# A change to a kernel

A Trainium2 kernel in raw Bass. Each change is traced through the code before it is run; then its result is given, and at the end why.

## The inputs

From the reference program:

~~~python
kernel_name = 'mk_gnn_resnorm_d4_gnn_r8_260f5a'
~~~

The reference program's inputs, by name, type and shape:

~~~text
x: float32 [1250, 512]
src: int32 [21250]
dst: int32 [21250]
edge_attr_4: float32 [21250, 4]
edge_attr_8: float32 [21250, 8]
L0_gnn_W_gat: float32 [512, 512]
L0_gnn_att_src: float32 [8, 64]
L0_gnn_att_dst: float32 [8, 64]
L0_gnn_gat_bias: float32 [512]
L0_gnn_bn_gamma: float32 [512]
L0_gnn_bn_beta: float32 [512]
L0_gnn_W_skip: float32 [512, 512]
L0_gnn_b_skip: float32 [512]
L1_gnn_W_up0: float32 [128, 128]
L1_gnn_W_up1: float32 [128, 128]
L1_gnn_W_mlp1: float32 [8, 64]
L1_gnn_W_mlp2: float32 [64, 64]
L1_gnn_W_mlp3: float32 [64, 64]
L1_gnn_W_mlp4: float32 [64, 512]
L1_gnn_W_out0: float32 [256, 128]
L1_gnn_W_out1: float32 [256, 128]
L2_gnn_W: float32 [512, 512]
L2_gnn_a: float32 [1024, 1]
L2_gnn_base_w: float32 [512, 512]
L2_gnn_spline_w: float32 [512, 512, 8]
L3_gnn_w: float32 [512, 1024]
~~~

## The kernel

This version passes the check below. Parts that the changes do not touch are left out, as marked.

~~~python
import numpy as np
import concourse.bass as bass
from concourse import mybir
from contextlib import ExitStack
N, D, E = 1250, 512, 21250
H, C = 8, 64
MUL, HID = 128, 64
NP, NB = 125, 10
KT = D // 128
EC = E // NP
GT = 4
GS = GT * 128
G = (E + NB * (GS - 1)) // GS
G += G % 2
RW = 16
R_DL, R_SRCF, R_SRCI, R_Y, R_F = 0, 1, 2, 4, 8
# ... lines 17 to 40 left out
NDG = G // 2
DGB = 4
# ... lines 43 to 48 left out
assert E // (EXACT + 1) <= MAXBIG
assert NB % WR == 0 and G % 4 == 0
HB = NB // 2
assert E + NDB * 127 <= NT * 128 and G % 4 == 0
assert NP * NB == N and NP * EC == E and ROUNDS * SB == EC and ROUNDS % 2 == 1
class Chain:
    def __init__(self, eng, sem):
        self.eng, self.sem, self.n, self.i, self.per, self.at = eng, sem, 0, None, 0, 0
    def link(self, ins):
        ins.then_inc(self.sem, 1)
        self.at += 1
        if self.i is None:
# ... lines 61 to 64 left out
    def trail(self, ins):
        ins.then_inc(self.sem, 1)
        self.at += 1
        self.eng.wait_ge(self.sem, (0 if self.i is None else self.i * self.per) + (self.n + self.at - 1))
    def enter(self, i, per):
        self.i, self.per, self.at = i, per, 0
    def leave(self, times):
        assert self.at == self.per, (self.at, self.per)
        self.n += times * self.per
        self.i, self.at = None, 0
def build(nc, a, out):
# ... lines 76 to 83 left out
    with ctx:
# ... lines 85 to 88 left out
        def sem(name):
            return ctx.enter_context(nc.semaphore(name))
# ... lines 91 to 95 left out
        h3_rows = dram("h3_rows", (G // 2, 128, GS))
# ... lines 97 to 115 left out
        ident = sb("ident", [128, 128])
# ... lines 117 to 136 left out
        def at(off, shape, dt=f32):
            size = int(np.prod(shape[1:]))
            words = size if dt in (f32, f32r, i32, u32) else (size + 1) // 2
            assert off + words <= ARENA
            v = arena[:shape[0], off:off + words]
            if dt != f32:
                v = v.bitcast(dt)
            if len(shape) == 3:
                v = v.rearrange("p (a b) -> p a b", a=shape[1])
            if len(shape) == 4:
                v = v.rearrange("p (a b c) -> p a b c", a=shape[1], b=shape[2])
            return v
        PS = ctx.enter_context(nc.psum_tensor("PS", [128, 8, 512], f32))
# ... lines 150 to 164 left out
        assert o[0] <= 12000
# ... lines 166 to 170 left out
        h_sb = at(23120, [NP, NB, D])
# ... lines 172 to 184 left out
        uv = sb("uv", [NP, NB, 2 * H])
# ... lines 186 to 205 left out
        rec_sb = at(9300, [128, NDG, 2 * GT * RW])
        cnt_ev = at(28300, [NP, 3, HALF], u16)
        nomask = at(13000, [NP, NB, N], bf16)
        as_b = at(1020, [NP, 2, N])
        junk = at(3580, [NP, 2, N], bf16)
        uvrow_sb = at(28300, [2 * H, N])
        UV = at(0, [NP, 2, 2, N])
        wt = at(5000, [NP, WR, N])
        OT = at(13000, [128, KT, N])
        hs = at(19300, [NP, NB, 3 * C])
        rrow = at(21400, [128, N])
        drow = at(28300, [128, N])
        dcol = sb("dcol", [NP, 2, NB])
# ... lines 219 to 224 stand in the diff
        bst1 = sb("bst1", [128, KT, 5, 6])
        mv1 = sb("mv1", [128, KT, 2])
        scl1 = sb("scl1", [128, KT])
        shf1 = sb("shf1", [128, KT])
        acc = at(0, [128, NDB * 256])
        ring = at(10240, [128, 2 * GT, D])
        xT1 = at(14336, [128, KT, N])
        xup_st = at(19500, [NP, 2, D])
        prod = at(14336, [128, 4, 8 * MUL])
        sel4 = at(18944, [128, 4, 4 * DB])
        eq4 = at(22700, [128, 2, 4 * DB])
        h3 = at(23530, [128, 2, GS])
# ... lines 237 to 289 left out
        s_cntt_ps = sem("s_cntt_ps")
        s_cols_cp = sem("s_cols_cp")
        s_cols_ps = sem("s_cols_ps")
        s_const0 = sem("s_const0")
        s_consts = sem("s_consts")
        s_cslot_ok = sem("s_cslot_ok")
        s_dst_in = sem("s_dst_in")
        s_den_io = sem("s_den_io")
        s_den_ps = sem("s_den_ps")
        s_dve_chain = sem("s_dve_chain")
        s_e2_ok = sem("s_e2_ok")
        s_e_ok = sem("s_e_ok")
# ... lines 302 to 307 stand in the diff
        s_gelu_ok = sem("s_gelu_ok")
        s_gidx_ok = sem("s_gidx_ok")
        s_gld_in0 = sem("s_gld_in0")
        s_gld_in1 = sem("s_gld_in1")
        s_gsum_ok = sem("s_gsum_ok")
        s_h3_in0 = sem("s_h3_in0")
        s_h3_in1 = sem("s_h3_in1")
        s_gc_ps = sem("s_gc_ps")
        s_h3_out0 = sem("s_h3_out0")
        s_h3_out1 = sem("s_h3_out1")
        s_h_cp = sem("s_h_cp")
        s_h_ps = sem("s_h_ps")
        s_head_free = sem("s_head_free")
        s_hid_ok = sem("s_hid_ok")
        s_hs_ok = sem("s_hs_ok")
# ... lines 323 to 328 left out
        s_mlp_done = sem("s_mlp_done")
# ... lines 330 to 379 left out
        s_uv2_in = sem("s_uv2_in")
# ... lines 381 to 384 left out
        s_uv_ok = sem("s_uv_ok")
        s_uvrow_ok = sem("s_uvrow_ok")
        s_uvt2_ps = sem("s_uvt2_ps")
# ... lines 388 to 410 left out
        s_y2_cp = sem("s_y2_cp")
        s_y3_cp = sem("s_y3_cp")
        s_y3_ps = sem("s_y3_ps")
        s_z_cp = sem("s_z_cp")
        s_zlo_ok = sem("s_zlo_ok")
        s_big_ok = sem("s_big_ok")
        s_big_ps = sem("s_big_ps")
        s_cntrow_out = sem("s_cntrow_out")
        s_zrow_out = sem("s_zrow_out")
        s_bigrow_in = sem("s_bigrow_in")
        s_z_ps = sem("s_z_ps")
        s_gath = [sem(f"s_gath{k}") for k in range(2 * GT)]
# ... lines 423 to 428 stand in the diff
        def fresh(m):
            return m % 2 == 1 and m + 1 < NM
        def products_in_order():
            yield from ((1, s) for s in range(4))
            for m in range(NM + 1):
                if m < NM:
                    yield from ((2, 2 * m + e) for e in (0, 0, 1, 1))
                if fresh(m):
                    yield from ((1, 2 * m + 2 + s) for s in range(4))
                if m >= 1:
                    yield from ((3, 2 * m - 2 + e) for e in (0, 0, 1, 1))
        def silus_in_order():
            yield from ((1, 0), (1, 1))
            for m in range(NM + 1):
                if m < NM:
                    yield 2, m
                if fresh(m):
                    yield 1, m + 1
                if m >= 1:
                    yield 3, m - 1
                if fresh(m):
# ... lines 450 to 455 stand in the diff
            return w.rearrange("(k p) n -> p k n", p=128)
        DEN_IO = 96 * (H // 2 - 1)
        def y2_bank(half, b):
            return (b + 6 + 5 * half) % 8
        def bass_row(v, p):
            return v.rearrange("(a n) -> a n", a=1).to_broadcast([p, v.shape[0]])
        @block.sync
        def _(sp):
            sp.dma_start(dsti, a["dst"].rearrange("(p e) -> p e", p=NP)).then_inc(s_dst_in, 16)
            sp.dma_start(srci, a["src"].rearrange("(p e) -> p e", p=NP)).then_inc(s_rec_in, 16)
            sp.dma_start(a4, a["edge_attr_4"].rearrange("(p e) k -> p e k", p=NP)).then_inc(s_rec_in, 16)
            sp.dma_start(a8, a["edge_attr_8"].rearrange("(p e) k -> p e k", p=NP)).then_inc(s_rec_in, 16)
            sp.dma_start(x_sb[:, HB:, :], a["x"].rearrange("(b p) n -> p b n", p=NP)[:, HB:, :]).then_inc(s_x_in1, 16)
            sp.wait_ge(s_wdiag_zero, 1)
            for q, name in enumerate(("L0_gnn_att_src", "L0_gnn_att_dst")):
                for h in range(H):
                    p0 = (h % 2) * C
                    sp.dma_start(att_d[p0:p0 + C, h // 2, q * H + h:q * H + h + 1], a[name][h:h + 1, :].rearrange("h c -> c h"))\
# ... lines 474 to 484 left out
                sp.dma_start(w_m2[q * HID:(q + 1) * HID, q * HID:(q + 1) * HID], a["L1_gnn_W_mlp2"]).then_inc(s_small_in, 16)
                sp.dma_start(w_m3[q * HID:(q + 1) * HID, q * HID:(q + 1) * HID], a["L1_gnn_W_mlp3"]).then_inc(s_small_in, 16)
            for q, name in enumerate(("L0_gnn_gat_bias", "L0_gnn_bn_gamma", "L0_gnn_bn_beta")):
                sp.dma_start(bnp[:, q, :], a[name]).then_inc(s_small_in, 16)
            sp.wait_ge(s_rows_cp, 3)
            sp.dma_start(as_rows, rows16).then_inc(s_rows_out, 16)
            sp.wait_ge(s_rows_out, 16)
            sp.wait_ge(s_max_stage, 1)
            def load_row(h):
                sp.dma_start(as_b[:, h % 2, :], as_rows[h:h + 1, :].to_broadcast([NP, N])).then_inc(s_asb_in0, 16)
            def hidden_out(n):
# ... lines 496 to 502 stand in the diff
                hidden_out(n)
            sp.wait_ge(s_uvrow_ok, 1)
            sp.dma_start(uv_rows, uvrow_sb).then_inc(s_rows_out, 16)
            sp.wait_ge(s_rows_out, 32)
            sp.wait_ge(s_uv_free, 2)
            for q in range(2):
                sp.dma_start(UV[:, 1, q, :], uv_rows[1 + q * H:2 + q * H, :].to_broadcast([NP, N])).then_inc(s_uv_in1, 16)
            with sp.Fori(0, H // 2 - 1) as i:
                for par in range(2):
                    sp.wait_ge(s_uv_free, i * 2 + (par + 3))
                    for q in range(2):
                        sp.dma_start(UV[:, par, q, :], uv_rows[bass.ds(i * 2 + (par + 2 + q * H), 1), :].to_broadcast([NP, N]))\
# ... lines 515 to 527 left out
            def load_recs(pair, par):
                sp.dma_start(gld[:, par, :], recs.rearrange("(p i t) k -> i p (t k)", i=NDG, t=TP)
# ... lines 530 to 577 left out
        def _(pool):
            pool.memset(upper[:], 1.0)
            pool.memset(ident[:], 0.0)
# ... lines 581 to 603 left out
            pool.affine_select(out=ident[:], in_=ident[:], compare_op=ALU.not_equal, fill=1.0, base=0,
# ... lines 605 to 614 left out
            for h in range(HROWS + 2, H):
                pool.wait_ge(s_asb_free, h + 1)
                pool.nop(nofuse=True)
                pool.dma_start(as_b[:, h % 2, :], as_rows[h:h + 1, :].to_broadcast([NP, N]))\
                    .then_inc(s_asb_in1 if h == HROWS + 2 else s_asb_in2, 16)
            pool.wait_ge(s_mlp_done, 1)
            pool.memset(hs[:, :, C:2 * C], 1.0).then_inc(s_hs1_ok, 1)
            with pool.Fori(0, H // 2 - 1) as i:
                pool.wait_ge(s_head_free, i * 2 + 4)
                pool.nop(nofuse=True)
                for q in range(2):
                    pool.dma_start(den_rows[bass.ds(i * 2 + q, 1), :], drow[q * C:q * C + 1, :]).then_inc(s_den_io, 16)
# ... lines 627 to 635 left out
                for q in range(2):
                    pool.dma_start(rrow[q * C:(q + 1) * C, :], rec_rows[bass.ds(i * 2 + q, 1), :].to_broadcast([C, N]))\
# ... lines 638 to 650 left out
            pool.dma_start(rrow[0:C, :], rec_rows[H - 2:H - 1, :].to_broadcast([C, N])).then_inc(s_den_io, 16)
# ... lines 652 to 684 left out
        def _(pe):
            t = nc.tensor
            def uv_transposes(src, nr, done, b0):
                for b in range(NB):
                    ins = t.transpose(PS[:nr, b0 + b // 4, (b % 4) * NP:(b % 4 + 1) * NP], src[:, b, 0:nr], ident[:NP, :NP])
# ... lines 690 to 707 left out
            def x_block(b):
# ... lines 709 to 712 left out
                for k in range(KT):
                    ins = t.transpose(PS[:, 4 + b % 2, k * 128:k * 128 + NP], x_sb[:, b, k * 128:(k + 1) * 128], ident[:NP, :NP])
# ... lines 715 to 721 left out
            def quad_rows(w, xt, q, bank, done):
                n0, n1 = q * 512, min(N, (q + 1) * 512)
                for k in range(KT):
                    ins = t.matmul(PS[32 * k:32 * k + 32, bank, 0:n1 - n0], w[:, k, :], xt[:, k, n0:n1], start=True, stop=True,
                                   tile_position=(0, 32 * k))
                ins.then_inc(done, 1)
            def row_part(q):
# ... lines 729 to 731 left out
                n0, n1 = q * 512, min(N, (q + 1) * 512)
                t.matmul(PS[:2 * H, 2 + q % 2, 0:n1 - n0], sel_r[:NP], rows4[:, n0:n1], start=True, stop=True).then_inc(s_rows_ps, 1)
            def w_transposed(c):
                if c >= 2:
                    pe.wait_ge(s_wa_cp, c - 1)
                for k in range(KT):
                    ins = t.transpose(PS[:, 2 + c % 2, k * 128:(k + 1) * 128], w_gat[:, k, c * 128:(c + 1) * 128], ident[:])
# ... lines 739 to 791 left out
            def count_pair(n):
# ... lines 793 to 797 left out
                for e in range(2):
                    for q, (n0, n1) in enumerate(((0, 512), (512, HALF))):
                        ins = t.matmul(PS[:NP, 2 * (n % 3) + q, 0:n1 - n0], oh_dst[:, n % (2 * WP), :, e],
                                       oh_src[:, 2 * (n % WP) + e, n0:n1], start=(e == 0), stop=(e == 1))
# ... lines 802 to 823 left out
            def max_rows(h):
                if h >= 2:
                    pe.wait_ge(s_asb_free, h + 1)
                for q in range(3):
                    n0, n1 = q * 512, min(N, (q + 1) * 512)
                    ins = t.matmul(PS[:NP, 3 * (h % 2) + q, 0:n1 - n0], ident[:2 * H, h:h + 1].to_broadcast([2 * H, NP]), rows16[:, n0:n1],
                                   start=True, stop=True)
                ins.then_inc(s_rows_ps, 1)
            def count_transposes(b, q):
# ... lines 833 to 836 left out
                for j in range(4 * q, min(NB, 4 * q + 4)):
                    o, c = PS[:NP, 6 + u % 2, (j % 4) * NP:(j % 4 + 1) * NP], cnt_f[:, b % 2, j * NP:(j + 1) * NP]
                    if j == b:
                        t.matmul(o, c, ident[:NP, :NP], start=True, stop=False)
                        ins = t.matmul(o, ident[:NP, :NP], ident[:NP, :NP], start=False, stop=True)
                    else:
                        ins = t.transpose(o, c, ident[:NP, :NP])
# ... lines 844 to 856 left out
            def feat_transposes(blk):
                if blk == 0:
                    pe.wait_ge(s_recs_clear, 16 * (NQ + 1))
                else:
                    pe.wait_ge(s_hid_ok, silu_no[1, blk * 2 - 1])
                if blk == 2:
                    pe.wait_ge(s_rec_ld1, 16)
                for d in range(width(blk)):
                    ins = t.transpose(PS[:, 0, d * 128:(d + 1) * 128], rec_sb[:, blk * DGB + d, :], ident[:])
# ... lines 866 to 872 left out
            def layer2(m):
                pe.wait_ge(s_hid_ok, max(silu_no[1, m], silu_no[2, m - 1] if m else 0))
                w = width(m // 2) * 128
                for e in range(2):
                    for q in range(2):
                        r, o = HID * q, HID * (q ^ e)
                        t.matmul(PS[o:o + HID, 4 + e, 0:w], w_m2[r:r + HID, r:r + HID], hid1[r:r + HID, (2 * m + e) % 4, 0:w],
                                 start=True, stop=True, tile_position=(r, o)).then_inc(s_mlp_ps, 1)
            def layer3(m):
                pe.wait_ge(s_hid_ok, max(silu_no[2, m], silu_no[3, m - 1] if m else 0))
                w = width(m // 2) * 128
                for e in range(2):
                    for q in range(2):
# ... lines 886 to 891 stand in the diff
                if m < NM:
                    layer2(m)
                    if m % 2 == 0 and m + 2 < NM:
                        feat_transposes(m // 2 + 1)
                    if fresh(m):
# ... lines 897 to 912 stand in the diff
            def den_columns():
                pe.wait_ge(s_head_free, H + 2)
                for b in range(NB):
                    ins = t.matmul(PS[:NP, 7, b:b + 1], drow[C:C + 1, b * NP:(b + 1) * NP], ones[C:C + 1, 0:1],
                                   start=True, stop=True, tile_position=(C, 0))
                ins.then_inc(s_den_ps, 1)
            def rec_rows():
                pe.wait_ge(s_rrow_ok, H // 2 + 1)
                for b in range(NB):
                    ins = t.matmul(PS[C:2 * C, b // 4, (b % 4) * NP:(b % 4 + 1) * NP],
                                   rcol[:, 1, b:b + 1].to_broadcast([NP, C]), ident[:NP, :NP], start=True, stop=True,
                                   tile_position=(0, C))
                ins.then_inc(s_den_ps, 1)
            def products_of_head(i, par):
                pe.wait_ge(s_hs_ok, i * 2 + (par + 1))
                pe.wait_ge(s_head_free, i * 2 + (par + 1))
                for sblk in range(NB):
                    pe.wait_ge(s_p_ok, i * (2 * NB) + (par * NB + sblk + 1))
                    for q in range(3):
                        n0, n1 = q * 512, min(N, (q + 1) * 512)
                        ins = t.matmul(PS[:, 3 * par + q, 0:n1 - n0], hs[:, sblk, par * C:par * C + 2 * C],
                                       wt[:, sblk % WR, n0:n1], start=(sblk == 0), stop=(sblk == NB - 1))
# ... lines 935 to 940 left out
            def back(b):
# ... lines 942 to 945 left out
                for k in range(KT):
                    ins = t.transpose(PS[:NP, 6 + b % 2, k * 128:(k + 1) * 128], OT[:, k, b * NP:(b + 1) * NP], ident[:])
                ins.then_inc(s_o_ps, 1)
            def x1_transposes(b):
# ... lines 950 to 952 left out
                for k in range(4):
                    src = x_sb[:, b, 0:MUL] if k == 0 else x_sb[:, b, MUL + k - 1:D:3]
                    ins = t.transpose(PS[:, 4 + b % 2, k * 128:k * 128 + NP], src, ident[:NP, :NP])
# ... lines 956 to 966 left out
            def w2_transposed(c):
                if c >= 1:
                    pe.wait_ge(s_wa_cp, KT + c + 1)
                for k in range(KT):
                    ins = t.transpose(PS[:, c % 2, k * 128:(k + 1) * 128], w_l2[:, k, c * 128:(c + 1) * 128], ident[:])
                ins.then_inc(s_wt_ps, 1)
            pe.wait_ge(s_gelu_ok, 1)
            for b in range(NB + 3):
                if b == 5:
                    pe.wait_ge(s_wl2_in, 32)
                    t.transpose(PS[:, 1, 0:2 * KT], a2r[:], ident[:2 * KT, :2 * KT]).then_inc(s_wt_ps, 1)
# ... lines 978 to 1030 left out
            def x2_transposes(b):
# ... lines 1032 to 1034 left out
                for k in range(KT):
                    ins = t.transpose(PS[:, 6 + b % 2, k * 128:k * 128 + NP], x_sb[:, b, k * 128:(k + 1) * 128], ident[:NP, :NP])
                ins.then_inc(s_xt_ps, 1)
            def msg_transposes(b):
                for h in range(2):
                    if b >= 2:
                        pe.wait_ge(s_mt_cp, 2 * (b - 2) + h + 1)
                    for k in range(4):
                        c0 = (4 * b + k) * 256 + h * 128
                        ins = t.transpose(PS[:, 2 * (b % 2) + h, k * 128:(k + 1) * 128], acc[:, c0:c0 + 128], ident[:])
# ... lines 1045 to 1068 left out
            for q in range(3):
                n0, n1 = q * 512, min(N, (q + 1) * 512)
                pe.wait_ge(s_r4_cp, 4 + q)
                t.matmul(PS[:NP, 3 + q, 0:n1 - n0], sel_r[:, 1:2].to_broadcast([128, NP]), rows4b[:, n0:n1], start=True, stop=True)\
# ... lines 1073 to 1076 left out
            def half_rows(hf):
                pe.wait_ge(s_uv2_ok, hf + 1)
                for q in range(2):
                    for j in range(HB):
                        ins = t.matmul(PS[:NP, 4 * hf + 2 * q + j // 4, (j % 4) * NP:(j % 4 + 1) * NP],
                                       uv[:, hf * HB + j, q:q + 1].to_broadcast([NP, NP]), ident[:NP, :NP], start=True, stop=True)
                        if j >= 3:
                            ins.then_inc(s_uvt2_ps, 1)
# ... lines 1085 to 1087 left out
            def agg_part(w, b0, k, c0=0, c1=N):
                for q in range(-(-(c1 - c0) // 512)):
                    n0, n1 = c0 + q * 512, min(c1, c0 + (q + 1) * 512)
                    ins = t.matmul(PS[:, b0 + q, 0:n1 - n0], w, P50[:, k, n0:n1], start=(k == 0), stop=(k == NB - 1))
# ... lines 1092 to 1094 left out
            for hf in range(2):
                pe.wait_ge(s_uv2_in, 6 + 4 * (hf + 1))
# ... lines 1097 to 1102 left out
            def column_sums():
                pe.wait_ge(s_l2_cp, 4)
                pe.wait_ge(s_psum_ok, NB - 1)
                for q in range(3):
                    n0, n1 = q * 512, min(N, (q + 1) * 512)
                    ins = t.matmul(PS[:, 5 + q, 0:n1 - n0], ones[:NP, 0:128], Psum[:, n0:n1], start=True, stop=True)
# ... lines 1109 to 1154 left out
            def x3_transposes(b):
# ... lines 1156 to 1158 left out
                for k in range(KT):
                    ins = t.transpose(PS[:, 1 + b % 2, k * 128:k * 128 + NP], x_sb[:, b, k * 128:(k + 1) * 128], ident[:NP, :NP])
# ... lines 1161 to 1216 left out
        def _(act):
# ... lines 1218 to 1223 left out
            def evac_T(dst, done, copied, banks, n0, layer, then):
                if layer:
                    ln_sqrt(layer, 0)
                for b in range(NB):
                    if layer and b + 1 < NB:
                        ln_sqrt(layer, b + 1)
                    act.wait_ge(done, n0 + b + 1)
                    A(dst[:, :, b * NP:(b + 1) * NP],
                      PS[:, banks[b % 2], :].rearrange("p (k n) -> p k n", k=KT)[:, :, 0:NP], ACT.Copy).then_inc(copied, 1)
# ... lines 1233 to 1236 left out
            def evac_uv(dst, nr, b0, ok, done):
                act.wait_ge(done, 1)
                for q in range(3):
                    n0, n1 = q * 4 * NP, min(N, (q + 1) * 4 * NP)
                    ins = A(dst[:, n0:n1], PS[:nr, b0 + q, 0:n1 - n0], ACT.Copy)
                ins.then_inc(ok, 1)
            def scale_lanes(j):
# ... lines 1244 to 1246 left out
                for n in range(SB):
                    r, e, c = (j % SBUFS) * PR + n // 2, n % 2, j * SB + n
                    ins = A(lane_dl[:, r, :, e], lane_oh[:, r, :, e], ACT.Copy, scale=dl1[:, c:c + 1])
                ins.then_inc(s_lane_cp, 1)
            def gat_out(b):
                act.wait_ge(s_h_ps, b + 1)
                A(h_sb[:, b, :], PS[:NP, 6 + b % 2, :], ACT.Copy).then_inc(s_h_cp, 1)
            def w_transposed(c):
                act.wait_ge(s_wt_ps, c + 1)
                A(wgT[:, c, :], PS[:, 2 + c % 2, :], ACT.Copy).then_inc(s_wa_cp, 1)
            for b in range(NB):
                act.wait_ge(s_xt_ps, b + 1)
                A(xT[:, :, b * NP:(b + 1) * NP],
                  PS[:, 4 + b % 2, :].rearrange("p (k n) -> p k n", k=KT)[:, :, 0:NP], ACT.Copy).then_inc(s_xt_cp, 1)
# ... lines 1261 to 1266 left out
            A(wa[:, :, 0:2 * H], PS[:, 2, 0:KT * 2 * H].rearrange("p (k n) -> p k n", k=KT), ACT.Copy).then_inc(s_wa_cp, 1)
            for b in range(HB, NB - 2):
                gat_out(b)
            def quad_out(q, bank):
                n0, n1 = q * 512, min(N, (q + 1) * 512)
                act.wait_ge(s_r4_ps, q + 1)
                A(rows4[:, n0:n1], PS[:NP, bank, 0:n1 - n0], ACT.Copy).then_inc(s_r4_cp, 1)
            def rows_out(q):
                n0, n1 = q * 512, min(N, (q + 1) * 512)
                act.wait_ge(s_rows_ps, q + 1)
                A(rows16[:, n0:n1], PS[:2 * H, 2 + q % 2, 0:n1 - n0], ACT.Copy).then_inc(s_rows_cp, 1)
# ... lines 1278 to 1291 left out
            def counts_out(n):
# ... lines 1293 to 1296 left out
                A(cnt_ev[:, n % 3, :], psv, ACT.Copy).then_inc(s_cnt_left, 1)
            def skip_out(b):
                act.wait_ge(s_skip_ps, b + 1)
                A(x_sb[:, b, :], PS[:NP, 6 + b % 2, :], ACT.Copy).then_inc(s_skip_cp, 1)
            for n in range(NPAIR):
                counts_out(n)
                if n == 1:
                    act.wait_ge(s_cols_ps, 1)
                    A(sc[:].rearrange("p b n -> p (b n)"), PS[:NP, 6, 0:NB * 2 * H], ACT.Copy).then_inc(s_cols_cp, 1)
# ... lines 1306 to 1308 left out
            def cast_counts(b):
                if b >= 2:
                    act.wait_ge(s_cntt_ps, 3 * (b - 1))
                A(cnt_f[:, b % 2, :], cd[:, b, :], ACT.Copy).then_inc(s_cntf_ok, 1)
            act.wait_ge(s_cnt_flushed, NPAIR)
            cast_counts(0)
            for b in range(NB):
                if b + 1 < NB:
                    cast_counts(b + 1)
                for q in range(3):
                    u, j0, j1 = 3 * b + q, 4 * q, min(NB, 4 * q + 4)
                    act.wait_ge(s_cntt_ps, u + 1)
                    A(cnt_s[:, j0:j1, b * NP:(b + 1) * NP],
                      PS[:NP, 6 + u % 2, 0:(j1 - j0) * NP].rearrange("p (j n) -> p j n", n=NP), ACT.Copy).then_inc(s_cnts_cp, 1)
# ... lines 1323 to 1325 left out
            act.dma_start(rec_sb[:, 0:2 * DGB, :], recs_by_lane[:, 0:2 * DGB, :]).then_inc(s_recs_clear, 16)
            act.dma_start(rec_sb[:, 2 * DGB:, :], recs_by_lane[:, 2 * DGB:, :]).then_inc(s_rec_ld1, 16)
            sc0 = 8.0 ** -0.5
            sc1 = SILU2 * float(HID) ** -0.5
            def feat_in(blk):
                act.wait_ge(s_ft_ps, blk + 1)
                if blk >= 2:
                    act.wait_ge(s_mlp_ps, mm_no[1, (blk - 2) * 4 + 3])
                w = width(blk) * 128
                A(fT[:, blk % 2, 0:w], PS[:, 0, 0:w], ACT.Copy).then_inc(s_ft_cp, 1)
            def silu1(m):
                w, s = width(m // 2) * 128, 2 * m % 4
                act.wait_ge(s_mlp_ps, max(mm_no[1, 2 * m + 1], mm_no[2, 2 * m - 3] if m >= 2 else 0))
                A(hid1[:, s:s + 2, 0:w], PS[:, s:s + 2, 0:w], ACT.Silu, scale=sc0).then_inc(s_hid_ok, 1)
            def silu2(m):
                w = width(m // 2) * 128
                act.wait_ge(s_mlp_ps, max(mm_no[2, 2 * m + 1], mm_no[3, 2 * m - 3] if m >= 2 else 0))
                A(hid2_of[m % 2][:, :, 0:w], PS[:, 4:6, 0:w], ACT.Silu, scale=sc1).then_inc(s_hid_ok, 1)
# ... lines 1344 to 1353 stand in the diff
            for m in range(NM + 1):
                if m < NM:
                    silu2(m)
                    if m % 2 == 0 and m + 2 < NM:
# ... lines 1358 to 1381 stand in the diff
                pv = PS[:, 3 * par:3 * par + 3, :].rearrange("p a n -> p (a n)")[:, 0:N]
                if par == 0:
                    act.wait_ge(s_norm_ok, i + 1)
                ins = A(drow[num:num + 1, :], pv[den:den + 1, :], ACT.Copy)
                if last:
                    ins.then_inc(s_head_free, 1)
                A(OT[num:num + C, bass.ds(i, 1), :].rearrange("p a n -> p (a n)"), pv[num:num + C, :], ACT.Copy)\
                    .then_inc(s_head_free, 1)
            h5 = h_sb.rearrange("p b (h c) -> p b h c", h=H)
            def next_features(h, par):
                act.wait_ge(s_pv_done, h * NB + WR)
                c0 = (1 - par) * 2 * C
                A(hs[:, :, c0:c0 + C], h5[:, :, bass.ds(h + 1, 1), :].rearrange("p b h c -> p b (h c)"), ACT.Copy)\
                    .then_inc(s_hs_ok, 1)
            def act_head(h, par, before, fill):
                for sblk in range(NB):
# ... lines 1398 to 1404 stand in the diff
                        next_features(h, par)
            act_head(0, 0, None, False)
            with act.Fori(0, H // 2 - 1) as i:
                act_head(i * 2 + 1, 1, (i * 2, i, 0), True)
                act_head(i * 2 + 2, 0, (i * 2 + 1, i, 1), True)
            act_head(H - 1, 1, (H - 2, H // 2 - 1, 0), False)
            evac_head(H - 1, H // 2 - 1, 1, True)
            def gelu(k, n0):
                o_k = OT[:, k, n0:n0 + N // 2]
                return A(o_k, o_k, ACT.Gelu, scale=scl1[:, k:k + 1], bias=shf1[:, k:k + 1])
            for part, ks in enumerate((range(KT - 1), range(KT - 1, KT))):
                k0, k1 = ks[0], ks[-1] + 1
# ... lines 1417 to 1425 left out
            def xup_out(b):
# ... lines 1427 to 1429 left out
                A(xup_st[:, b % 2, :], PS[:NP, 2 + b % 2, :], ACT.Copy, scale=float(MUL) ** -0.5).then_inc(s_xup_cp, 1)
                if b == 3:
                    act.wait_ge(s_wt_ps, KT + 2)
                    A(a2[:].rearrange("p q t -> p (q t)"), PS[:, 1, 0:2 * KT], ACT.Copy).then_inc(s_wa_cp, 1)
                if 4 <= b < 4 + KT:
                    act.wait_ge(s_wt_ps, KT + (b - 4) + 3)
                    A(w2T[:, b - 4, :], PS[:, b % 2, :], ACT.Copy).then_inc(s_wa_cp, 1)
            evac_T(xT1, s_xt_ps, s_xt_cp, (4, 5), NB, 1, xup_out)
            act.wait_ge(s_wt_ps, 2 * KT + 3)
            A(wa2[:, :, 0:2], PS[:, 5, 0:KT * 2].rearrange("p (k n) -> p k n", k=KT), ACT.Copy).then_inc(s_wa_cp, 1)
            act.wait_ge(s_w1_in, 16 * 6)
            A(w_o0[:, 1, :], w_o0[:, 1, :], ACT.Copy, scale=3.0 ** -0.5).then_inc(s_wo_ok, 1)
            def scaled_onehots(m, par, n, n4):
# ... lines 1443 to 1446 left out
                for y in range(4):
                    ins = A(sel4[:, s, y * DB:(y + 1) * DB], eq4[:, m // 4, s * DB:(s + 1) * DB], ACT.Copy,
                            scale=gslot[:, par, c + R_Y + y:c + R_Y + y + 1])
# ... lines 1450 to 1454 left out
            def x2_in(b):
                act.wait_ge(s_xt_ps, 2 * NB + b + 1)
                A(xT2[:, :, b * NP:(b + 1) * NP],
                  PS[:, 6 + b % 2, :].rearrange("p (k n) -> p k n", k=KT)[:, :, 0:NP], ACT.Copy).then_inc(s_xt_cp, 1)
            m5 = msgT.rearrange("p (h j) (b n) -> p h j b n", h=2, n=DB)
            def msg_in(b):
                for h in range(2):
                    act.wait_ge(s_mt_ps, 2 * b + h + 1)
                    A(m5[:, h, :, 4 * b:4 * b + 4, :].rearrange("p j b n -> p b j n"),
                      PS[:, 2 * (b % 2) + h, :].rearrange("p (b j n) -> p b j n", b=4, n=DB), ACT.Copy).then_inc(s_mt_cp, 1)
# ... lines 1465 to 1473 left out
            for q in range(3):
                n0, n1 = q * 512, min(N, (q + 1) * 512)
                act.wait_ge(s_r4_ps, 4 + q)
                A(rows4b[:, n0:n1], PS[:, q, 0:n1 - n0], ACT.Copy).then_inc(s_r4_cp, 1)
            for q in range(3):
                n0, n1 = q * 512, min(N, (q + 1) * 512)
                act.wait_ge(s_st_ps, q + 1)
                A(st_b[:, n0:n1], PS[:NP, 3 + q, 0:n1 - n0], ACT.Copy).then_inc(s_st_ok, 1)
            act.wait_ge(s_cols_ps, 2)
            A(sc[:, :, 0:2], PS[:NP, 6, 0:NB * 2].rearrange("p (b n) -> p b n", n=2), ACT.Copy).then_inc(s_cols_cp, 1)
            HW = HB * NP
            def half_rows(hf):
                for q in range(2):
                    for c in range(2):
                        n0, n1 = hf * HW + c * 4 * NP, hf * HW + min(HB, 4 * (c + 1)) * NP
                        act.wait_ge(s_uvt2_ps, 6 + 4 * hf + 2 * q + c + 1)
                        A(UV2[:, q, n0:n1], PS[:NP, 4 * hf + 2 * q + c, 0:n1 - n0], ACT.Copy).then_inc(s_uv2_in, 1)
# ... lines 1491 to 1498 left out
            for hf in range(2):
                for f in range(2):
                    b0 = 4 * hf + 2 * f
                    act.wait_ge(s_l2_agg, 2 * hf + f + 1)
                    A(aggT[:, f, hf * HW:(hf + 1) * HW], PS[:, b0:b0 + 2, :].rearrange("p a n -> p (a n)")[:, 0:HW], ACT.Copy)\
                        .then_inc(s_l2_cp, 1)
            act.wait_ge(s_l2_agg, 6)
            A(aggT[:, 2, :], PS[:, 0:3, :].rearrange("p a n -> p (a n)")[:, 0:N], ACT.Copy).then_inc(s_l2_cp, 1)
            def as3(v):
                return v.rearrange("p (k n) -> p k n", k=KT)
            for half in range(2):
                av = aggT[:, :, half * HW:(half + 1) * HW]
                if half == 0:
                    act.wait_ge(s_aggT_ok, KT - 1)
                    A(as3(silu_at[0])[:, 0:KT - 1, :], av[:, 0:KT - 1, :], ACT.Silu).then_inc(s_silu_ok, 1)
                    act.wait_ge(s_aggT_ok, KT)
                    A(as3(silu_at[0])[:, KT - 1, :], av[:, KT - 1, :], ACT.Silu).then_inc(s_silu_ok, 1)
                else:
                    act.wait_ge(s_aggT_ok, KT + 1)
                    A(as3(silu_at[1]), av, ACT.Silu).then_inc(s_silu_ok, 1)
                with act.Fori(0, NSPL // 2) as i:
                    for par in range(2):
                        act.wait_ge(s_cslot_ok, i * 2 + (8 * half + par + 1))
                        A(as3(sv), av, ACT.Abs, scale=KAPPA / STEP, bias=cslot[:, par:par + 1]).then_inc(s_sv_ok, 1)
# ... lines 1523 to 1526 left out
            def z_out(b):
                act.wait_ge(s_z_ps, b + 1)
                A(z_hi[:NP, b, :], PS[:NP, ZB[b % len(ZB)], :], ACT.Copy).then_inc(s_z_cp, 1)
            def kept_counts(k):
                A(cnt50[:NP, k, :], cnt_s[:, k, :], ACT.Copy, scale=keep[:, k:k + 1]).then_inc(s_p3_ok, 1)
# ... lines 1532 to 1534 left out
            def x3_in(b):
                act.wait_ge(s_xt_ps, 3 * NB + b + 1)
                A(xT3[:, :, b * NP:(b + 1) * NP],
                  PS[:, 1 + b % 2, :].rearrange("p (k n) -> p k n", k=KT)[:, :, 0:NP], ACT.Copy).then_inc(s_xt_cp, 1)
# ... lines 1539 to 1559 left out
            A(big_z[:], big_zrow, ACT.Copy).then_inc(s_z_cp, 1)
# ... lines 1561 to 1563 left out
        def _(dve):
# ... lines 1565 to 1600 left out
            link(v.tensor_copy(pair_e[:], base_e[:].unsqueeze(2).to_broadcast([NP, NDB, 2])))
# ... lines 1602 to 1604 left out
            link(v.tensor_tensor(as_pairs(val_s), as_pairs(cum_e), pair_e[:].unsqueeze(2).to_broadcast([NP, NDB, EC // 2, 2]),
# ... lines 1606 to 1644 left out
            link(v.tensor_copy(pair_k[:], base.unsqueeze(2).to_broadcast([NP, NBK, 2])))
            val_s = val_k.bitcast(i16)
            link(v.tensor_tensor(as_pairs(val_s), as_pairs(cum_k), pair_k[:].unsqueeze(2).to_broadcast([NP, NBK, EC // 2, 2]), ALU.add))
# ... lines 1648 to 1658 left out
            v.tensor_reduce(sel_r[:], ident[:].rearrange("p (k r) -> p r k", k=KT)[:, 0:2 * H, :], X, ALU.add)
            dve.wait_ge(s_recs_clear, 16 * NQ)
            for j in range(ROUNDS):
# ... lines 1662 to 1664 left out
                def of_pairs(vals, width):
                    return vals[:, j * SB:(j + 1) * SB].rearrange("p (a t) -> p a t", t=2).unsqueeze(2)\
                        .to_broadcast([NP, PR, width, 2])
                def numbers(width):
                    return iota2[:NP, 0:2 * width].rearrange("p (c t) -> p c t", t=2).unsqueeze(1).to_broadcast([NP, PR, width, 2])
# ... lines 1670 to 1677 left out
                if j == 10:
                    dve.wait_ge(s_small_in, 16 * NSM)
                    for k in range(KT):
                        d = w_skip[:, k, k * 128:(k + 1) * 128]
                        v.tensor_tensor(d, d, ident[:], ALU.add)
# ... lines 1683 to 1698 left out
            def dst_onehots(w):
                if w >= 2:
                    dve.wait_ge(s_cnt_ps, WP * (w - 1))
                v.tensor_tensor(oh_dst[:, w % 2 * WP:(w % 2 + 1) * WP],
                                iota2[:, 0:2 * NP].rearrange("p (c t) -> p c t", t=2).unsqueeze(1).to_broadcast([128, WP, NP, 2]),
                                srt_d[:, 2 * WP * w:2 * WP * (w + 1)].rearrange("p (a t) -> p a t", t=2).unsqueeze(2)
                                .to_broadcast([128, WP, NP, 2]), ALU.is_equal).then_inc(s_oha_ok, 1)
# ... lines 1706 to 1729 left out
            def make_mask(mk, cm, loops):
                link(v.tensor_scalar(mk, cm, 0.0, NEG, ALU.is_equal, ALU.mult))
                if loops:
                    for b in range(NB):
                        d = mk[:, b, b * NP:(b + 1) * NP]
                        ins = v.scalar_tensor_tensor(d, ident[:NP, :NP], 0.0, d, ALU.is_equal, ALU.mult)
# ... lines 1736 to 1738 left out
            dve.sem_inc(s_asb_free, 2)
            for h in range(H):
# ... lines 1741 to 1749 left out
                for b in range(NB):
                    (link if b == NB - 1 else ch.trail)(
                         v.tensor_tensor_reduce(out=junk[:, b % 2, :], in0=nomask[:, b, :], in1=row, scale=1.0,
                                                scalar=NEG, op0=ALU.add, op1=ALU.max, accum_out=mx1[:, b:b + 1]))
                v.tensor_copy(mxh[:, h, :], mx1[:]).then_inc(s_asb_free, 1)
                if h == 1:
                    dve.wait_ge(s_cnts_cp, 3 * NB)
                    dve.sem_inc(s_max_stage, 1)
                dve.wait_ge(s_asb_free, h + 3)
            def softmax_terms(nh, center, neigh, mxv, guard):
                mt = at(18200, [NP, NB * nh]) if nh > 1 else at(27000, [NP, NB])
                mt3 = mt.rearrange("p (b h) -> p b h", h=nh)
                link(v.tensor_tensor(mt3, mxv, center, ALU.add))
                link(v.scalar_tensor_tensor(mt, mt, SLOPE, mt, ALU.mult, ALU.max))
                link(v.tensor_tensor(uv[:, :, 0:nh], center, mt3, ALU.subtract))
                link(v.scalar_tensor_tensor(uv[:, :, nh:2 * nh], center, SLOPE, mt3, ALU.mult, ALU.subtract))
                v.tensor_scalar(sc8[:, 0:nh, :], neigh, 1.0 - SLOPE, None, ALU.mult)
                link(v.tensor_scalar(sc2[:, 0:nh, :], neigh, SLOPE, None, ALU.mult))
            softmax_terms(H, sc[:, :, H:2 * H], sc[:, :, 0:H].rearrange("p b h -> p h b"),
                          mxh[:].rearrange("p h b -> p b h"), False)
            dve.sem_inc(s_uv_ok, 1)
            dve.sem_inc(s_uv_free, 2)
            dve.sem_inc(s_head_free, 2)
# ... lines 1773 to 1779 stand in the diff
            def p_tile(dst, e, cm, ok):
                v.scalar_tensor_tensor(dst, e, 1.0, cm, ALU.min, ALU.mult).then_inc(ok, 1)
            def first_step(h, i, par, sblk):
                if sblk == 0:
                    v.tensor_copy(c8[:, par, :], sc8[:, bass.ds(h, 1), :].rearrange("p a b -> p (a b)"))
                    link(v.tensor_copy(c2[:, par, :], sc2[:, bass.ds(h, 1), :].rearrange("p a b -> p (a b)")))
                    dve.wait_ge(s_uv_in0 if par == 0 else s_uv_in1, i * 32 + 32)
                dve.wait_ge(s_pv_done, h * NB + (sblk + 1))
                t_tile(wt[:, sblk % WR, :], UV[:, par, 0, :], UV[:, par, 1, :], c8[:, par, sblk:sblk + 1], s_t_ok)
            def recip_columns(i):
                dve.wait_ge(s_den_io, i * 96 + 48)
# ... lines 1791 to 1801 left out
            def dve_head(h, i, par, last=False, rec=None):
                for sblk in range(NB):
                    if sblk + LEAD < NB:
                        first_step(h, i, par, sblk + LEAD)
                    elif not last:
                        first_step(h + 1, i + par, 1 - par, sblk + LEAD - NB)
                    dve.wait_ge(s_e_ok, h * NB + (sblk + 1))
                    p_tile(wt[:, sblk % WR, :], wt[:, sblk % WR, :], cnt_s[:, sblk, :], s_p_ok)
                    if sblk + LEAD == NB:
                        dve.wait_ge(s_t_ok, h * NB + NB)
                        dve.sem_inc(s_uv_free, 1)
                    if sblk == 5 and rec is not None:
                        recip_columns(rec)
                    if sblk == 8 and last:
                        last_reciprocals(0)
                    if sblk == NB - 1 and rec is not None:
# ... lines 1818 to 1823 stand in the diff
                ch.enter(i, 2)
                dve_head(i * 2 + 1, i, 1)
                dve_head(i * 2 + 2, i + 1, 0, rec=i)
            ch.leave(H // 2 - 1)
            dve_head(H - 1, H // 2 - 1, 1, last=True)
            def bn_part(k):
                for q in range(5):
                    ins = v.bn_stats(bst1[:, k, q, :], OT[:, k, q * (N // 5):(q + 1) * (N // 5)])
                return ins
            def bn_variance(k0, k1):
                for k in range(k0, k1):
                    ins = bn_part(k)
# ... lines 1836 to 1854 left out
            v.tensor_tensor(o_last[0:C, :], o_last[0:C, :], rrow[0:C, :], ALU.mult)
# ... lines 1856 to 1859 left out
            o_head = o_last[C:2 * C, :]
            v.tensor_tensor(o_head[:, 0:8 * NP].rearrange("p (a n) -> p a n", a=2), o_head[:, 0:8 * NP].rearrange("p (a n) -> p a n", a=2),
                            PS[C:2 * C, 0:2, 0:4 * NP], ALU.mult)
            v.tensor_tensor(o_head[:, 8 * NP:N], o_head[:, 8 * NP:N], PS[C:2 * C, 2, 0:2 * NP], ALU.mult).then_inc(s_norm_ok, 1)
# ... lines 1864 to 1869 left out
            def layernorm(layer, add, had=0):
                n0 = (layer - 1) * NB
                for b in range(NB + 1):
# ... lines 1873 to 1875 left out
                    if b >= 1:
                        dve.wait_ge(s_ln_sd, n0 + b)
# ... lines 1878 to 1880 left out
                dve.wait_ge(s_x_ok, n0 + NB)
# ... lines 1882 to 1887 left out
            for b in range(NB):
                d = cnt_s[:, b, b * NP:(b + 1) * NP]
                ins = v.tensor_tensor(d, d, ident[:NP, :NP], ALU.subtract)
# ... lines 1891 to 1893 left out
            dve.sem_inc(s_prod_ok, TP)
            dve.sem_inc(s_scat_done, 4)
            dve.sem_inc(s_sel_ok, 2 * TP)
            dve.sem_inc(s_gsum_ok, 4)
            def products(m, par, n, n_pair, n_gath):
# ... lines 1899 to 1901 left out
                if m % 4 == 0:
                    dve.wait_ge(s_sel_ok, n + (2 * TP - 4))
                    dl = gslot[:, par, :].rearrange("p (t k) -> p t k", k=RW)[:, m:m + 4, R_DL:R_DL + 1]
                    v.tensor_tensor(eq4[:, m // 4, :].rearrange("p (t n) -> p t n", t=4),
                                    iota_dst[:, 0:DB].unsqueeze(1).to_broadcast([128, 4, DB]),
                                    dl.to_broadcast([128, 4, DB]), ALU.is_equal).then_inc(s_eq_ok, 1)
# ... lines 1908 to 1912 left out
                v.tensor_tensor(pr[:, :, 0, :], w[:, 0:3:2, :], xg[:, 0:1, :].to_broadcast([128, 2, MUL]), ALU.mult)
                v.tensor_tensor(pr[:, :, 1:4, :], w[:, 1:4:2, :].unsqueeze(2).to_broadcast([128, 2, 3, MUL]),
                                xg[:, 1:4, :].unsqueeze(1).to_broadcast([128, 2, 3, MUL]), ALU.mult).then_inc(s_prod_ok, 1)
# ... lines 1916 to 1940 left out
            dve.sem_inc(s_acc_done, 1)
# ... lines 1942 to 1952 left out
            HW = HB * NP
            mt2 = at(27000, [NP, NB])
            def half_terms(hf):
                bs = slice(hf * HB, (hf + 1) * HB)
                for b in range(hf * HB, (hf + 1) * HB):
                    (link if b % HB in (0, HB - 1) else ch.trail)(
                         v.tensor_tensor_reduce(out=junk2[:, b % 2, :], in0=nomask2[:, b, :], in1=st_b, scale=1.0, scalar=NEG,
# ... lines 1960 to 1965 left out
                v.tensor_tensor(uv[:, bs, 0], sc[:, bs, 0], mt2[:, bs], ALU.subtract)
                link(v.scalar_tensor_tensor(uv[:, bs, 1], sc[:, bs, 0], SLOPE, mt2[:, bs], ALU.mult, ALU.subtract))
                dve.sem_inc(s_uv2_ok, 1)
# ... lines 1969 to 1972 left out
            dve.sem_inc(s_sp_free, 1)
# ... lines 1974 to 1978 left out
            for u in range(2 * NB + 1):
                if u % NB == 0 and u < 2 * NB:
                    dve.wait_ge(s_uv2_in, 10 + 4 * (u // NB))
# ... lines 1982 to 2051 left out
            def list_big():
# ... lines 2053 to 2058 left out
                link(v.tensor_tensor(bsel[:], bslot[:].unsqueeze(2).to_broadcast([NP, NB, MAXBIG]),
                                     iota_dst[:NP, 0:MAXBIG].unsqueeze(1).to_broadcast([NP, NB, MAXBIG]), ALU.is_equal))
                link(v.tensor_tensor(bsel[:], bsel[:], big[:].unsqueeze(2).to_broadcast([NP, NB, MAXBIG]), ALU.mult))
                link(v.tensor_tensor(bnode[:], bsel[:], node_no[:].unsqueeze(2).to_broadcast([NP, NB, MAXBIG]), ALU.mult))
                v.tensor_reduce(bred[:, 0, :], bnode[:].rearrange("p k r -> p r k"), X, ALU.add)
                link(v.tensor_reduce(bred[:, 1, :], bsel[:].rearrange("p k r -> p r k"), X, ALU.add))
                v.tensor_copy(blist[:].rearrange("p q (g r) -> p q g r", g=4)[:, :, :, 0:MAXBIG],
                              bred[:].unsqueeze(2).to_broadcast([NP, 2, 4, MAXBIG])).then_inc(s_big_ok, 1)
# ... lines 2067 to 2108 left out
_INS = ("x", "src", "dst", "edge_attr_4", "edge_attr_8", "L0_gnn_W_gat", "L0_gnn_att_src", "L0_gnn_att_dst",
# ... lines 2110 to 2134 left out
~~~

## The check

Each version is built for the chip and then run in the instruction-level simulator with its race detector on. The run must end, and the outputs must be finite and agree with the reference within bounds. A version can fail by a data race, a semaphore race, a deadlock, NaN or inf, wrong values, a read of memory that it has not written, or a refusal by the build. The simulator fills memory that was never written with NaN and refuses most reads of bytes that still belong to an earlier tile.

## Change 1, to the kernel above

~~~diff
--- before.py
+++ after.py
@@ -219,6 +219,7 @@
         rcol = sb("rcol", [NP, 2, NB])
         fT = at(6110, [128, 2, GS])
         hid1, hid3 = at(19300, [128, 4, GS]), at(7140, [128, 4, GS])
+        hid3_end = at(13000, [128, 4, GS // 2])
         hid2_of = (at(21348, [128, 2, GS]), at(28300, [128, 2, GS]))
         w_m1, w_m2, w_m3 = sb("w_m1", [128, 128]), sb("w_m2", [128, 128]), sb("w_m3", [128, 128])
         bnp = sb("bnp", [128, 3, KT])
@@ -302,6 +303,7 @@
         s_empty_ok = sem("s_empty_ok")
         s_fin_ok = sem("s_fin_ok")
         s_h3_out2 = sem("s_h3_out2")
+        s_h3_end = sem("s_h3_end")
         s_h3_out3 = sem("s_h3_out3")
         s_ft_cp = sem("s_ft_cp")
         s_ft_ps = sem("s_ft_ps")
@@ -423,6 +425,7 @@
         s_h3_out = [s_h3_out0, s_h3_out1, s_h3_out2, s_h3_out3]
         block = ctx.enter_context(nc.Block())
         NCH = -(-NDG // DGB) * 4
+        assert NDG % DGB == DGB // 2
         def width(blk):
             return min(DGB, NDG - blk * DGB)
         NM = NCH // 2
@@ -450,6 +453,8 @@
                     yield 1, m + 2
         mm_no = {key: k + 1 for k, key in enumerate(products_in_order())}
         silu_no = {key: k + 1 for k, key in enumerate(silus_in_order())}
+        def hid3_of(m):
+            return hid3_end if m >= NM - 2 else hid3
         def hid2(n):
             return hid2_of[n // 2 % 2][:, n % 2, :]
         def kview(w):
@@ -496,7 +501,8 @@
                 sp.wait_ge(s_hid_ok, silu_no[3, n // 2])
                 d0, nd = n // 4 * DGB, width(n // 4)
                 sp.dma_start(h3_rows[d0:d0 + nd, :, n % 4 * 128:(n % 4 + 1) * 128].rearrange("d p n -> p d n"),
-                             hid3[:, n % 4, 0:nd * 128].rearrange("p (d n) -> p d n", d=nd)).then_inc(s_h3_out[n % 4], 16)
+                             hid3_of(n // 2)[:, n % 4, 0:nd * 128].rearrange("p (d n) -> p d n", d=nd))\
+                  .then_inc(s_h3_end if n // 2 >= NM - 2 else s_h3_out[n % 4], 16)
             load_row(HROWS)
             load_row(HROWS + 1)
             for n in range(NCH):
@@ -886,6 +892,12 @@
                         r, o = HID * q, HID * (q ^ e)
                         t.matmul(PS[o:o + HID, 6 + e, 0:w], w_m3[r:r + HID, r:r + HID], hid2(2 * m + e)[r:r + HID, 0:w],
                                  start=True, stop=True, tile_position=(r, o)).then_inc(s_mlp_ps, 1)
+            def row_products(q, col):
+                for b in range(NB):
+                    ins = t.transpose(PS[:NP, 3 * q + b // 4, (b % 4) * NP:(b % 4 + 1) * NP],
+                                      uv[:, b, col:col + 1].to_broadcast([NP, NP]), ident[:NP, :NP])
+                    if b % 4 == 3 or b == NB - 1:
+                        ins.then_inc(s_uvt2_ps, 1)
             feat_transposes(0)
             layer1(0)
             for m in range(NM + 1):
@@ -897,16 +909,13 @@
                         layer1(m // 2 + 1)
                 if m >= 1:
                     layer3(m - 1)
-            def row_products(q, col):
-                for b in range(NB):
-                    ins = t.matmul(PS[:NP, 3 * q + b // 4, (b % 4) * NP:(b % 4 + 1) * NP],
-                                   uv[:, b, col:col + 1].to_broadcast([NP, NP]), ident[:NP, :NP], start=True, stop=True)
-                    if b % 4 == 3 or b == NB - 1:
-                        ins.then_inc(s_uvt2_ps, 1)
-            pe.wait_ge(s_uv_ok, 1)
-            for q in range(2):
-                row_products(q, q * H)
+                if m == NM - 1:
+                    pe.wait_ge(s_uv_ok, 1)
+                    row_products(0, 0)
+                    pe.wait_ge(s_hid_ok, silu_no[2, NM - 1])
+                    row_products(1, H)
             pe.wait_ge(s_uv2_in, 6)
+            pe.wait_ge(s_hid_ok, silu_no[3, NM - 1])
             uv_transposes(uv, 2 * H, s_uvt_ps, 5)
             pe.wait_ge(s_uvrow_ok, 1)
             pe.wait_ge(s_hs1_ok, 1)
@@ -1344,10 +1353,18 @@
             def silu3(m):
                 w, s = width(m // 2) * 128, 2 * m % 4
                 act.wait_ge(s_mlp_ps, mm_no[3, 2 * m + 1])
-                if m >= 2:
+                if 2 <= m < NM - 2:
                     act.wait_ge(s_h3_out[s], 16 * (m // 2))
                     act.wait_ge(s_h3_out[s + 1], 16 * (m // 2))
-                A(hid3[:, s:s + 2, 0:w], PS[:, 6:8, 0:w], ACT.Silu, scale=sc1).then_inc(s_hid_ok, 1)
+                A(hid3_of(m)[:, s:s + 2, 0:w], PS[:, 6:8, 0:w], ACT.Silu, scale=sc1).then_inc(s_hid_ok, 1)
+            def rows_in(dst, q, n):
+                for c in range(3):
+                    n0, n1 = c * 4 * NP, min(N, (c + 1) * 4 * NP)
+                    act.wait_ge(s_uvt2_ps, n + 3 * q + c + 1)
+                    A(dst[:, q, n0:n1], PS[:NP, 3 * q + c, 0:n1 - n0], ACT.Copy).then_inc(s_uv2_in, 1)
+            def first_features(par):
+                A(hs[:, :, par * 2 * C:par * 2 * C + C], h_sb.rearrange("p b (h c) -> p b h c", h=H)[:, :, par, :], ACT.Copy)\
+                    .then_inc(s_hs_ok, 1)
             feat_in(0)
             silu1(0)
             silu1(1)
@@ -1358,24 +1375,14 @@
                         feat_in(m // 2 + 1)
                 if fresh(m):
                     silu1(m + 1)
+                if m >= NM - 1:
+                    rows_in(UV[:, 0, :, :], m - (NM - 1), 0)
                 if m >= 1:
                     silu3(m - 1)
                 if fresh(m):
                     silu1(m + 2)
-            def rows_in(dst, n):
-                for q in range(2):
-                    for c in range(3):
-                        n0, n1 = c * 4 * NP, min(N, (c + 1) * 4 * NP)
-                        act.wait_ge(s_uvt2_ps, n + 3 * q + c + 1)
-                        A(dst[:, q, n0:n1], PS[:NP, 3 * q + c, 0:n1 - n0], ACT.Copy).then_inc(s_uv2_in, 1)
-            for par in range(2):
-                A(hs[:, :, par * 2 * C:par * 2 * C + C], h_sb.rearrange("p b (h c) -> p b h c", h=H)[:, :, par, :], ACT.Copy)\
-                    .then_inc(s_hs_ok, 1)
+            act.sem_inc(s_mlp_done, 1)
             A(expw[:], epsc[0:1, 0:1], ACT.Exp, scale=0.0)
-            rows_in(UV[:, 0, :, :], 0)
-            for q in range(4):
-                act.wait_ge(s_h3_out[q], 16 * (NCH // 4))
-            act.sem_inc(s_mlp_done, 2)
             def evac_head(h, i, par, last=False):
                 act.wait_ge(s_pv_done, h * NB + (NB + WR))
                 num, den = par * C, C - par * C
@@ -1398,7 +1405,11 @@
                     act.wait_ge(s_t_ok, h * NB + (sblk + 1))
                     A(wt[:, sblk % WR, :], wt[:, sblk % WR, :], ACT.Exp, bias=c2[:, par, sblk:sblk + 1]).then_inc(s_e_ok, 1)
                     if sblk == 0 and before is None:
+                        first_features(0)
                         evac_uv(uvrow_sb, 2 * H, 5, s_uvrow_ok, s_uvt_ps)
+                    if sblk == 3 and before is None:
+                        first_features(1)
+                        act.wait_ge(s_h3_end, 64)
                     if sblk == 2 and before is not None:
                         evac_head(*before)
                     if sblk == 4 and fill:
@@ -1773,7 +1784,6 @@
             dve.sem_inc(s_norm_ok, 1)
             dve.sem_inc(s_pv_done, WR)
             dve.wait_ge(s_uv2_in, 6)
-            dve.wait_ge(s_mlp_done, 1)
             dve.sem_inc(s_uv_in0, 32)
             def t_tile(dst, U, V, cc, ok):
                 v.scalar_tensor_tensor(dst, U, cc, V, ALU.add, ALU.max).then_inc(ok, 1)
@@ -1818,6 +1828,9 @@
                         dve.wait_ge(s_den_io, rec * 96 + 96)
                         normalise(rec)
             for sblk in range(LEAD):
+                if sblk == 1:
+                    for q in range(4):
+                        dve.wait_ge(s_h3_out[q], 16 * (NM - 2) // 2)
                 first_step(0, 0, 0, sblk)
             dve_head(0, 0, 0)
             with dve.Fori(0, H // 2 - 1) as i:
~~~

### Trace

1. Hunks in order.
- `hid3_end = at(13000, [128, 4, GS // 2])`: new arena view.
- `s_h3_end`: new semaphore.
- `assert NDG % DGB == DGB // 2`.
- `hid3_of(m)`: picks `hid3_end` for m >= NM-2.
- `hidden_out`: new source, and `s_h3_end` for the last chunks.
- PE: `row_products` defined earlier, now `t.transpose`; called at m == NM-1, with a new wait on `silu_no[3, NM - 1]` before `uv_transposes`.
- ACT `silu3`: wait range and destination. `rows_in` takes one q and is called inside the loop. `first_features` moves into head 0. The four `s_h3_out` waits go, and `s_mlp_done` gets 1 instead of 2.
- ACT head 0: `first_features(0)` at sblk 0; `first_features(1)` and the wait on `s_h3_end` at sblk 3.
- DVE: wait on `s_mlp_done` removed; waits on `s_h3_out` before step 1.

2. Constants. G = (21250+5110)//512 = 51, made even: 52. NDG = 26, and 26 % 4 = 2 = DGB//2, so the assert holds. NCH = 28, NM = 14. `width(6)` = 2, so the last w is 256 = GS//2. `hid3_end` serves m = 12 and 13, both in block 6, so `0:w` fits exactly, and n = 24..27 map to rows 0..3.

3. Arena words.
- `hid3_end`: 13000..14024.
- `nomask`: 13000..19250; `OT`: 13000..18000.
- `wt`: from 5000, 1250 words a slot.
- `fT`: 6110..7134; `hid3`: 7140..9188; `rec_sb`: 9300..12628.
- `hid1`: 19300..21348; `hs`: 19300..21220.
- `hid2_of`: 21348..22372 and 28300..29324.
- `UV[:, 0]`: 0..2500; `as_b`: 1020..3520; `uvrow_sb`: from 28300.

So `hid3_end` lies on `nomask` before it and `OT` after it.

4. Can `silu3(12)` write `hid3_end` while DVE still reads `nomask`? On ACT at m = 13 the order is `silu2(13)`, `rows_in(UV[:, 0, :, :], 0, 0)`, `silu3(12)`. That `rows_in` waits on `s_uvt2_ps` 1..3, and PE raises it only after `pe.wait_ge(s_uv_ok, 1)`. DVE raises `s_uv_ok` after the max loop and the linked terms built on `mxh`. The chain DVE, PE, ACT orders the write behind the last `nomask` read. `silu3(13)` comes later still.

5. Can `OT` be written while the store DMAs read `hid3_end`? The first `OT` write is `evac_head(0, ...)`, in head 1 at sblk 2. ACT earlier passes `act.wait_ge(s_h3_end, 64)` in head 0 at sblk 3. Four DMAs (n = 24..27) add 16 each, so 64 means that all have landed; sharing is harmless since only the full total is awaited.

6. `hid3` and `wt`. `silu3` for m = 2..11 waits 16*(m//2): m = 11 waits for 80, which is n = 2, 6, 10, 14, 18 (and 3, 7, ...), the five earlier stores. Every `s_h3_out[q]` gets n = 0..23, six stores, 96 in all. DVE waits `16 * (NM - 2) // 2` = 96, reachable and exact. Slot 0 of `wt` (5000..6250), written before that wait, touches `fT` at 6110 but not `hid3`. `fT` is read by layer 1. DVE has passed `s_uv2_in` 6, which needs `row_products(1, H)`, behind all of layer 1 on PE; the Trainium skill's TensorE page says that matmuls complete in program order. Slot 1 (6250..7500) reaches `hid3` and is behind the 96 wait, provided LEAD exceeds 1. LEAD's line is left out; a loop testing `sblk == 1` over `range(LEAD)` suggests it, and nothing printed contradicts it. `rec_sb` reads also precede on PE.

7. PSUM. `row_products(0, 0)` writes banks 0, 1, 2. Their last readers are `silu1(12)` (0, 1) and `silu1(13)` (2, 3); `layer2(13)` waited for `silu_no[1, 13]`, so both are complete. `row_products(1, H)` writes 3, 4, 5; banks 4 and 5 are read by `silu2(13)`, and `pe.wait_ge(s_hid_ok, silu_no[2, NM - 1])` closes that. `layer3(13)` writes 6 and 7 after `silu_no[3, 12]`. `uv_transposes` uses 5, 6, 7: bank 5 is guarded by `s_uv2_in` 6, banks 6 and 7 by the new wait on `silu_no[3, 13]`. Head 0 writes 0..2, already evacuated; head 1 writes 3..5, with bank 5's `evac_uv` read covered by `s_uvrow_ok`.

8. Does the interleaving deadlock? PE at m = 13: `layer2(13)`, `layer3(12)`, wait `s_uv_ok`, rows 0, wait `silu2(13)`, rows 1; m = 14: `layer3(13)`. ACT at m = 13: `silu2(13)`, rows 0, `silu3(12)`; m = 14: rows 1, `silu3(13)`. `silu2(13)` needs only `layer2(13)`; `layer3(13)` needs `silu3(12)`, which needs `layer3(12)` and rows 0; rows 1 precedes `layer3(13)` on PE. No cycle. Does DVE need the MLP before `s_uv_ok`? The printed max loop waits on `s_cnts_cp`, `s_asb_free` and its rows. `load_row` is issued on SP before `hidden_out`, and the Pool loads wait on `s_asb_free`. So DVE gets there.

9. Counts. `row_products` increments at b = 3, 7, 9: three per q; `rows_in` waits 3q+c+1, giving 1..6. `s_uv2_in` still reaches 6. `silu_no` and `mm_no` order is unaffected, as `rows_in` increments neither `s_hid_ok` nor `s_mlp_ps`.

10. Transpose operand. `in_` is `uv[:, b, col:col+1].to_broadcast([NP, NP])`, fp32 in SBUF, output fp32 PSUM. `in_.T[m, n]` = uv[n], the value that the matmul gave. Later matmuls into these banks use `start=True`, so the bits left behind do not matter. The PSUM page allows transposes that write the input dtype. Width 500 fits a bank. The Trainium skill does not say whether a zero step is refused for a transpose; the replaced matmul had the same stationary view, and the skill's description makes a transpose a matmul with a mode on.

11. `hs` over `hid1`. Pool's `memset` waits `s_mlp_done` 1. ACT increments after waiting for the last product, `mm_no[3, 27]`, so every layer 2 read of `hid1` is complete. The only printed waits on `s_mlp_done` ask for 1, so dropping the increment to 1 starves none. `first_features` writes columns 0..64 and 128..192, Pool 64..128: disjoint.

12. Head 0. ACT sblk 0 runs Exp, `first_features(0)` (`s_hs_ok` 1), `evac_uv`. PE waits `s_uvrow_ok`, then `s_hs_ok` 1. Is `s_hs_ok` 2 late? Head 1 alone needs it, and `next_features` first runs in head 1, giving 3. Progress to sblk 3 needs `t_ok` 4; DVE needs only Exp, `s_pv_done` (seeded with WR) and PE. The stores behind `s_h3_end` depend on `silu3(13)`, already issued. No cycle.

13. `uvrow_sb` over `hid2_of[1]`: `layer3(13)` reads it, and PE runs it before `uv_transposes`, which `evac_uv` awaits. `UV[:, 0]` over `as_b`: DVE's reads precede `s_uv_ok`, as in step 4. A later reader of `h3_rows` lies in lines left out; ACT and DVE between them have awaited every store in head 0.

14. Weighing: nothing found fails. The riskiest access is `silu3(12)` into bytes of `nomask`, closed by `rows_in` being issued ahead of it on ACT with PE behind `pe.wait_ge(s_uv_ok, 1)`. What remains uncertain is LEAD and the builder's view of the broadcast transpose. The forecast is that the version should pass.

Verdict before the run: it passes the check (chance of passing: 86 in 100).

### Result

The version passed the check.

## Why change 1 passed

A near version failed with a semaphore race:

~~~text
SemaphoreRace: DVE (I-8882) waits for semaphore $141 s_h3_out0 >= 96, which can be met by SP (I-148) (incremented it to 96) and also by SP (I-156) (incremented it to 112): on hardware the wait may pass after either.
~~~

From that version to this one:

~~~diff
--- before.py
+++ after.py
@@ -304,4 +304,5 @@
         s_fin_ok = sem("s_fin_ok")
         s_h3_out2 = sem("s_h3_out2")
+        s_h3_end = sem("s_h3_end")
         s_h3_out3 = sem("s_h3_out3")
         s_ft_cp = sem("s_ft_cp")
@@ -501,5 +502,6 @@
                 d0, nd = n // 4 * DGB, width(n // 4)
                 sp.dma_start(h3_rows[d0:d0 + nd, :, n % 4 * 128:(n % 4 + 1) * 128].rearrange("d p n -> p d n"),
-                             hid3_of(n // 2)[:, n % 4, 0:nd * 128].rearrange("p (d n) -> p d n", d=nd)).then_inc(s_h3_out[n % 4], 16)
+                             hid3_of(n // 2)[:, n % 4, 0:nd * 128].rearrange("p (d n) -> p d n", d=nd))\
+                  .then_inc(s_h3_end if n // 2 >= NM - 2 else s_h3_out[n % 4], 16)
             load_row(HROWS)
             load_row(HROWS + 1)
@@ -1408,6 +1410,5 @@
                     if sblk == 3 and before is None:
                         first_features(1)
-                        for q in range(4):
-                            act.wait_ge(s_h3_out[q], 16 * (NCH // 4))
+                        act.wait_ge(s_h3_end, 64)
                     if sblk == 2 and before is not None:
                         evac_head(*before)
~~~

The weak place is DVE's wait before it fills `wt` slot 1 (words 6250 to 7500), which overlaps `hid3` (from 7140), still being read by SP's stores. It waits `dve.wait_ge(s_h3_out[q], 16 * (NM - 2) // 2)`, that is 96. `hidden_out` sends n = 24 to 27 to `s_h3_end`, so each `s_h3_out[q]` receives only six stores (q = 0: n = 0, 4, 8, 12, 16, 20). Since 96 is the whole total, all six have landed.

In the near version the stores of n = 24 to 27 also raised `s_h3_out[n % 4]`, to 112. The message names two SP instructions on `s_h3_out0`, I-148 reaching 96 and I-156 reaching 112; likely they are n = 20 and n = 24. SP only waits for `s_hid_ok` between them, and `silu3` waits on `s_h3_out` only for `2 <= m < NM - 2`, so nothing makes the sixth store land before the seventh adds.

The rule is in the message, and the Trainium skill's DMA page agrees: completion is not FIFO per issuing engine, and two DMAs in flight on one semaphore can fill each other's count. `act.wait_ge(s_h3_end, 64)` likewise asks for the whole total of four stores before `evac_head` writes `OT` over `hid3_end`. The near version on a chip: not run.

The trace in hindsight. The forecast was right. Step 6 decided it: six stores per `s_h3_out[q]`, "96 in all", "reachable and exact"; step 5 did the same for `s_h3_end`. Neither spelled out that a seventh store on that semaphore would be the race. Step 12 is false in "DVE needs only Exp, `s_pv_done` (seeded with WR) and PE": before `first_step` with sblk 1 DVE also waits for `s_h3_out[q]` at 96. There is still no cycle, since those stores need `silu3` only up to m = 11, issued on ACT before head 0. Step 6 rested on LEAD, whose line is left out, and step 10 left the builder's acceptance open; the pass settles that acceptance for the build and simulator, and that no race was reported with the real LEAD.

To carry over. When a new wait asks for a middle count on a semaphore shared by several DMAs, check whether a later DMA can be issued before that count is reached; the count is safe if it is the semaphore's whole total or if the later DMA's increment is ordered after that wait or after the increments that it counts.
